# A change to a kernel

A Trainium2 kernel in raw Bass. Each change is traced through the code before it is run; then its result is given, and at the end why.

## The inputs

The reference program's inputs, by name, type and shape:

~~~text
x: float32 [2, 256, 64, 64]
L0_conv_w_qkv: float32 [768, 256]
L0_conv_w_proj: float32 [256, 256]
L1_conv_g_w: float32 [256, 256]
L1_conv_g_b: float32 [256]
L1_conv_theta_w: float32 [64, 64]
L1_conv_theta_b: float32 [64]
L1_conv_phi_w: float32 [64, 192]
L1_conv_phi_b: float32 [64]
L1_conv_W_w: float32 [256, 256]
L1_conv_W_b: float32 [256]
L1_conv_bn_gamma: float32 [256]
L1_conv_bn_beta: float32 [256]
L1_conv_bn_mean: float32 [256]
L1_conv_bn_var: float32 [256]
~~~

## The kernel

This version passes the check below. Parts that the changes do not touch are left out, as marked.

~~~python
from contextlib import ExitStack
import concourse.bass as bass
from concourse import mybir
ALU = mybir.AluOpType
ACT = mybir.ActivationFunctionType
AX = mybir.AxisListType
F32 = mybir.dt.float32
F16 = mybir.dt.float16
BF16 = mybir.dt.bfloat16
I32 = mybir.dt.int32
B, C, H, W = 2, 256, 64, 64
N = H * W
CT = C // 128
HEADS, D = 8, 32
G = 4
NG = HEADS // G
CH = 512
NC = N // CH
JT = N // 128
CM = C // 4
M = N // 4
MT = M // 128
LP = G * CH // 128
EPS = 1e-5
QS = 16.0
MW = 1024.0
MW1 = 256.0
SCORE1 = 1.0 / (QS * QS)
PS = 1024.0
WS = 256.0
YS = 1.0 / (QS * WS)
# ... lines 32 to 43 stand in the diff
    return 1 if k <= 2 else 2 if k <= 4 else k - 2
# ... lines 45 to 63 stand in the diff
    with ExitStack() as root:
        used = {}
        def unique(name):
            used[name] = used.get(name, 0) + 1
            return name if used[name] == 1 else f"{name}_{used[name]}"
        def sb(ctx, name, shape, dt=F32):
            return ctx.enter_context(nc.sbuf_tensor(unique(name), shape, dt))
        def sem(ctx, name):
            return ctx.enter_context(nc.semaphore(unique(name)))
        scores6 = root.enter_context(nc.psum_tensor("scores6", [128, 6 * CH], F32))
        bank = [scores6[:, i * 3 * CH:(i + 1) * 3 * CH] for i in range(2)]
        buf = [scores6[:, i * 2 * CH:(i + 1) * 2 * CH] for i in range(NBUF)]
        psOL = root.enter_context(nc.psum_tensor("psOL", [128, 2 * CH], F32))
        psO, psL = psOL[:, 0:CH], psOL[:, CH:2 * CH]
        def slot(i):
            return scores6[:, (i % 6) * CH:(i % 6 + 1) * CH]
        wq_sb = sb(root, "wq_sb", [128, CT, 3 * C])
        wp_sb = sb(root, "wp_sb", [128, CT, C])
        cw = [sb(root, f"cw_{n}", [128, CT, CM + CM + C], F16) for n in ("hi", "lo")]
        col = sb(root, "col", [128, CT, 8])
        tb_sb = sb(root, "tb_sb", [CM, 2])
        sA = sb(root, "sA", [128, CT, 4])
        epsc = sb(root, "epsc", [128, 1])
        ident = sb(root, "ident", [128, 128])
        ones = sb(root, "ones", [128, D])
# ... lines 89 to 95 stand in the diff
            with nc.Block() as block:
                @block.gpsimd
                def _(pool):
                    for s in sems[0::5]:
                        pool.sem_clear(s)
                @block.vector
                def _(dve):
                    for s in sems[1::5]:
                        dve.sem_clear(s)
                @block.scalar
                def _(act):
                    for s in sems[2::5]:
                        act.sem_clear(s)
                @block.tensor
                def _(pe):
                    for s in sems[3::5]:
                        pe.sem_clear(s)
                @block.sync
                def _(sp):
                    for s in sems[4::5]:
                        sp.sem_clear(s)
        with ExitStack() as ctx:
# ... lines 118 to 123 left out
            s_sq = sem(ctx, "s_sq")
# ... lines 125 to 133 left out
            with nc.Block() as block:
                @block.sync
                def _(sp):
                    for dst, src in loads:
                        sp.dma_start(dst, src).then_inc(s_w, 16)
                    sp.wait_ge(s_zero, 2)
                    for dst, src in small:
                        sp.dma_start(dst, src).then_inc(s_w, 16)
                    sp.wait_ge(s_w, 16 * (len(loads) + len(small)))
                @block.gpsimd
                def _(pool):
                    nc.gpsimd.memset(ident[:], 0.0).then_inc(s_id, 1)
                    pool.wait_ge(s_id, 1)
                    nc.gpsimd.affine_select(out=ident[:], in_=ident[:], compare_op=ALU.not_equal, fill=1.0,
                                            base=0, pattern=[[-1, 128]], channel_multiplier=1).then_inc(s_id, 1)
                    pool.wait_ge(s_id, 2)
                @block.vector
                def _(dve):
# ... lines 152 to 156 left out
                    for h in range(G):
                        last = nc.vector.memset(heads[h * D:(h + 1) * D, h * D:(h + 1) * D], 1.0)
# ... lines 159 to 167 left out
                    nc.vector.reciprocal(sA[:, :, 1], sA[:, :, 0]).then_inc(s_bn, 1)
                    dve.wait_ge(s_sq, 1)
                    nc.vector.tensor_tensor(sA[:, :, 1], sA[:, :, 0], col[:, :, 2], ALU.mult).then_inc(s_bn, 1)
                    nc.vector.tensor_tensor(col[:, :, 6], col[:, :, 1], col[:, :, 4], ALU.subtract).then_inc(s_bn, 1)
                    dve.wait_ge(s_bn, 4)
                    nc.vector.tensor_tensor(col[:, :, 7], col[:, :, 6], sA[:, :, 1], ALU.mult).then_inc(s_bn, 1)
                    dve.wait_ge(s_bn, 5)
                    nc.vector.tensor_tensor(sA[:, :, 2], col[:, :, 7], col[:, :, 3], ALU.add).then_inc(s_bn, 1)
                    nc.vector.tensor_scalar(sA[:, :, 3], sA[:, :, 1], 1.0 / (PS * QS), None, ALU.mult).then_inc(s_bn, 1)
                    dve.wait_ge(s_bn, 7)
                @block.scalar
                def _(act):
                    act.wait_ge(s_w, 16 * (len(loads) + len(small)))
                    nc.scalar.activation(cw[0][:], cw32[:], ACT.Copy, scale=WS).then_inc(s_cw, 1)
                    act.wait_ge(s_bn, 2)
                    nc.scalar.activation(sA[:, :, 0], sA[:, :, 1], ACT.Sqrt).then_inc(s_sq, 1)
# ... lines 184 to 201 stand in the diff
                        s_st = sem(c2, "s_st")
                        s_sq = sem(c2, "s_sqr")
                        s_nm = sem(c2, "s_nm")
                        s_nx = sem(c2, "s_nx")
# ... lines 206 to 212 stand in the diff
                            def _(pe):
                                def norms(u):
                                    pe.wait_ge(s_sq, u + 1)
                                    if u >= 2:
                                        pe.wait_ge(s_nx, u - 1)
                                    nc.tensor.matmul((psO, psL)[u % 2], heads[:], sq[u % 2][:], start=True, stop=True
                                                     ).then_inc(s_nm, 1)
                                for u in range(NU):
                                    k, c = divmod(u, NC)
                                    if u >= 6:
                                        pe.wait_ge(s_ev, u - 5)
                                    if g == 0 and k == 0:
                                        pe.wait_ge(s_x[c], 16)
                                    for t in range(CT):
                                        w = wq_sb[:, t, k * C + g * 128:k * C + (g + 1) * 128]
                                        last = nc.tensor.matmul(slot(u), w, X[:, t, c * CH:(c + 1) * CH],
# ... lines 229 to 232 left out
                                for q in range(JT // 4):
                                    if q >= 6:
                                        pe.wait_ge(s_ve, q - 5)
                                    else:
                                        pe.wait_ge(s_ev, NU + q - 5)
                                    for r in range(4):
                                        j = 4 * q + r
                                        for t in range(CT):
                                            last = nc.tensor.matmul(
                                                slot(NU + q)[:, r * 128:(r + 1) * 128], X[:, t, j * 128:(j + 1) * 128],
                                                wq_sb[:, t, 2 * C + g * 128:2 * C + (g + 1) * 128],
                                                start=(t == 0), stop=(t == CT - 1))
                                    last.then_inc(s_vm, 1)
                                    if q < 2:
                                        norms(NU - 2 + q)
                                    if q == 3:
                                        pe.wait_ge(s_b, 2)
                                        nc.tensor.transpose(psO[0:1, 0:128], bound[:, 2:3], ident[:, :]).then_inc(s_nm, 1)
                            @block.scalar
# ... lines 252 to 265 stand in the diff
                                    nc.scalar.copy(V[:, 4 * q:4 * q + 4, :].rearrange("p j n -> p (j n)"), slot(NU + q)
                                                   ).then_inc(s_ve, 1)
                            @block.vector
                            def _(dve):
                                def largest(u):
                                    dve.wait_ge(s_nm, u + 1)
# ... lines 272 to 281 stand in the diff
                                largest(NU - 2)
                                largest(NU - 1)
                                dve.wait_ge(s_nx, NU)
                                nc.vector.tensor_reduce(bound[:, 0:2], nmax[:].rearrange("p (k c) -> p k c", k=2),
                                                        AX.X, ALU.max).then_inc(s_b, 1)
                                dve.wait_ge(s_b, 1)
                                nc.vector.tensor_tensor(bound[:, 2:3], bound[:, 0:1], bound[:, 1:2], ALU.mult
                                                        ).then_inc(s_b, 1)
# ... lines 290 to 296 stand in the diff
                                    if q:
                                        dve.wait_ge(s_ve, q)
# ... lines 299 to 389 stand in the diff
                        s_ready = sem(c2, "s_ready")
                        s_exp = sem(c2, "s_exp")
                        s_pv = sem(c2, "s_pv")
                        s_add = sem(c2, "s_add")
                        s_sum = sem(c2, "s_sum")
                        s_o_free = sem(c2, "s_o_free")
                        s_l_free = sem(c2, "s_l_free")
                        s_out = sem(c2, "s_out")
                        s_inv = sem(c2, "s_inv")
                        s_r = sem(c2, "s_ri")
# ... lines 400 to 416 stand in the diff
                                        last = nc.tensor.matmul(psO[h * D:(h + 1) * D, :],
                                                                V[:, j, h * D:(h + 1) * D],
# ... lines 419 to 508 stand in the diff
                                            dve.wait_ge(s_add, (c + 1) * ADDS + n - (sum_of(n) != sum_of(n - 1)))
                                            old = acc[:, sum_of(n)]
                                        nc.vector.tensor_tensor(acc[:, sum_of(n)], old, new, ALU.add).then_inc(s_add, 1)
                                        if n == ADDS // 2 and not first:
                                            dve.wait_ge(s_out, 16 * (c + 1))
                                            nc.vector.reciprocal(Ls[:, g, bass.ds(c - 1, 1), :],
                                                                 Ls[:, g, bass.ds(c - 1, 1), :]).then_inc(s_inv, 1)
                                chunk(0, True)
                                with dve.Fori(1, NC) as c:
# ... lines 518 to 532 stand in the diff
                s_ww = sem(ctx, "s_ww")
                Yh = sb(ctx, "Yh", [128, CT, N], F16)
                Yl = sb(ctx, "Yl", [128, CT, N], F16)
                s_yh = sem(ctx, "s_yh")
                s_yl = sem(ctx, "s_yl")
                s_rec = sem(ctx, "s_rec")
                s_mm = sem(ctx, "s_mm1")
                s_ev = sem(ctx, "s_ev1")
                with ExitStack() as c2:
                    R = sb(c2, "R", [128, CT, N])
# ... lines 543 to 545 left out
                    with nc.Block() as block:
                        @block.sync
                        def _(sp):
                            def spread(c):
                                cs = slice(c * CH, (c + 1) * CH)
# ... lines 551 to 567 left out
                        def _(dve):
                            def normalise(c):
                                cs = slice(c * CH, (c + 1) * CH)
# ... lines 571 to 573 left out
                            def low(u):
                                c, t = divmod(u, CT)
                                cs = slice(c * CH, (c + 1) * CH)
# ... lines 577 to 583 left out
                            for u in range(NC * CT):
# ... lines 585 to 587 left out
                                cs = slice(c * CH, (c + 1) * CH)
# ... lines 589 to 596 left out
                        def _(act):
                            for u in range(NC * CT):
                                c, t = divmod(u, CT)
                                act.wait_ge(s_ev, u + 1)
                                nc.scalar.activation(Yh[:, t, c * CH:(c + 1) * CH], X[:, t, c * CH:(c + 1) * CH],
                                                     ACT.Copy, scale=QS).then_inc(s_yh, 1)
# ... lines 603 to 616 left out
                TB = sb(ctx, "TB", [128, N], F16)
                PA = sb(ctx, "PA", [128, M], F16)
                PB = sb(ctx, "PB", [128, M], F16)
# ... lines 620 to 622 left out
                with ExitStack() as c2:
# ... lines 624 to 632 left out
                    UN = 4
                    with nc.Block() as block:
                        @block.gpsimd
                        def _(pool):
                            nc.gpsimd.memset(TB[CM:128, :].bitcast(F32), 0.0).then_inc(s_pad, 1)
                            nc.gpsimd.memset(PB[CM:128, :].bitcast(F32), 0.0).then_inc(s_pad, 1)
                            pool.wait_ge(s_pad, 2)
                            nc.gpsimd.memset(PB[CM:CM + 1, :], MW1).then_inc(s_pad, 1)
                            pool.wait_ge(s_pad, 3)
# ... lines 642 to 710 left out
                        def _(sp):
                            sp.wait_ge(s_hi, NC)
                            sp.dma_start(TB[0:CM, :], TA[0:CM, :]).then_inc(s_cp, 16)
                            sp.wait_ge(s_hi, NC + 1)
                            sp.dma_start(PA[CM:128, :], PA[0:CM, :]).then_inc(s_cp, 16)
                            sp.wait_ge(s_cp, 32)
# ... lines 717 to 756 left out
                        def _(pool):
                            for i in range(JT):
                                pool.wait_ge(s_mx, i + 1)
                                nc.gpsimd.tensor_scalar(m16[:, i:i + 1], mx[:, i:i + 1], -SCORE1, None, ALU.mult
                                                        ).then_inc(s_m16, 1)
                                pool.wait_ge(s_m16, i + 1)
                                nc.gpsimd.tensor_copy(stat[:, 0, i:i + 1], m16[:, i:i + 1]).then_inc(s_mb, 1)
# ... lines 764 to 780 left out
                            def scores(c, p, k):
                                o = NE * p + k
                                for r in range(SZ[k]):
                                    m = slice((3 * k + r) * 128, (3 * k + r + 1) * 128)
                                    dst = bank[o % 2][:, r * CH:(r + 1) * CH]
                                    nc.tensor.matmul(dst, PA[:, m], TA[:, bass.ds(c * CH, CH)], start=True, stop=False)
                                    last = nc.tensor.matmul(dst, PB[:, m], TB[:, bass.ds(c * CH, CH)],
                                                            start=False, stop=True)
                                last.then_inc(s_s, 1)
# ... lines 790 to 944 left out
~~~

## The check

Each version is built for the chip and then run in the instruction-level simulator with its race detector on. The run must end, and the outputs must be finite and agree with the reference within bounds. A version can fail by a data race, a semaphore race, a deadlock, NaN or inf, wrong values, a read of memory that it has not written, or a refusal by the build. The simulator fills memory that was never written with NaN and refuses most reads of bytes that still belong to an earlier tile.

## Change 1, to the kernel above

~~~diff
--- before.py
+++ after.py
@@ -32,12 +32,9 @@
 LIMIT = 60.0
 SCORE = 1.0 / (QS * QS * float(D) ** 0.5)
 RING = 4
-SIZES = ([2, 2] * 15 + [2, 1, 1]) * 2
 NBUF = 3
-NOPS = len(SIZES)
-UNITS = JT * G
-STARTS = [sum(SIZES[:o]) for o in range(NOPS)]
-SUM_PE = [9, 20, 31]
+LAG = 2
+SUM_PE = [7, 15, 23, 31]
 SUM_V = [j for j in range(JT) if j not in SUM_PE]
 def adds_through(j):
     k = sum(1 for t in SUM_V if t <= j)
@@ -45,19 +42,11 @@
 ADDS = adds_through(JT - 1)
 def sum_of(n):
     return n % 2 if n < 2 else (n + ADDS) % 2
-DONE_BY = [next(o for o in range(NOPS) if STARTS[o] + SIZES[o] >= G * (j + 1)) for j in range(JT)]
-VALUES_AT = [d + 1 for d in DONE_BY]
-SUMS_AT = [DONE_BY[j] + 2 for j in SUM_PE]
-ACC_AT = [NOPS + 1, NOPS + 3]
-O_AT, L_AT = 3, 8
-WORK = [(at, "values", j) for j, at in enumerate(VALUES_AT)]
-WORK += [(at, "sums", j) for j, at in zip(SUM_PE, SUMS_AT)]
-WORK += [(at, "acc", k) for k, at in enumerate(ACC_AT)]
-TAIL = max(at for at, _, _ in WORK) + 1 - NOPS
-ORDER = sorted((w for w in WORK if w[1] != "values"), key=lambda w: w[0])
-FIRST_SUM, LAST_SUM = ORDER[0][1:], ORDER[-1][1:]
-assert all(at >= DONE_BY[j] for at, what, j in WORK if what != "acc") and FIRST_SUM[0] == "sums"
-assert NOPS % NBUF == 0 and sum(SIZES) == UNITS and SUM_V[:4] == [0, 1, 2, 3]
+NSUM = len(SUM_PE) + 2
+ACC_AFTER = [JT + 1, JT + 2]
+O_AT, L_AT = 3, 9
+TERMS = [(0, 0), (0, 1), (1, 0)]
+assert SUM_V[:4] == [0, 1, 2, 3] and JT % RING == 0
 def conv_seq(nc, x, wqkv, wproj, gw, tw, pw, ww, vectors, biases, out, r_dram, r1_dram):
     x_v = x.rearrange("b (t p) n -> b p t n", p=128)
     out_v = out.rearrange("b (t p) n -> b p t n", p=128)
@@ -89,7 +78,7 @@
         X = sb(root, "X", [128, CT, N])
         O = sb(root, "O", [128, CT, N])
         heads = sb(root, "heads", [128, 128], BF16)
-        safe = sb(root, "safe", [1, 1], I32)
+        safe = sb(root, "safe", [1, NG], I32)
         L = sb(root, "L", [128, CH])
         Ls = sb(root, "Ls", [128, NG, NC, LP])
         def end_phase(ctx, sems):
@@ -184,18 +173,16 @@
             end_phase(ctx, [s_cw, s_w, s_zero, s_id, s_sq, s_bn, s_hd])
         def layer0(b):
             with ExitStack() as ctx:
-                Qst = sb(ctx, "Qst", [128, G, N], F16)
-                Kst = sb(ctx, "Kst", [128, G, N], F16)
+                Q = sb(ctx, "Q", [128, 2, N], F16)
+                K = sb(ctx, "K", [128, 2, N], F16)
                 V = sb(ctx, "V", [128, JT, G * D])
+                QK = (Q, K)
                 s_x = [sem(ctx, f"s_x{c}") for c in range(NC)]
-                s_pad = sem(ctx, "s_pad")
                 s_mm = sem(ctx, "s_mm")
                 s_ev = sem(ctx, "s_ev")
                 s_hi = sem(ctx, "s_hi")
                 for g in range(NG):
                     with ExitStack() as c2:
-                        hi = [sb(c2, f"hi{k}", [128, N], F16) for k in range(2)]
-                        lo = [sb(c2, f"lo{k}", [128, N], F16) for k in range(2)]
                         sq = [sb(c2, f"sq{k}", [128, CH], BF16) for k in range(2)]
                         nmax = sb(c2, "nmax", [128, 2 * NC])
                         bound = sb(c2, "bound", [128, 4])
@@ -206,7 +193,6 @@
                         s_vm = sem(c2, "s_vm")
                         s_ve = sem(c2, "s_ve")
                         s_b = sem(c2, "s_b")
-                        s_z = sem(c2, "s_z")
                         NU = 2 * NC
                         with nc.Block() as block:
                             @block.tensor
@@ -252,14 +238,13 @@
                             def _(act):
                                 for u in range(NU):
                                     k, c = divmod(u, NC)
+                                    cs = slice(c * CH, (c + 1) * CH)
                                     act.wait_ge(s_mm, u + 1)
-                                    nc.scalar.activation(hi[k][:, c * CH:(c + 1) * CH], slot(u), ACT.Copy,
-                                                         scale=QS).then_inc(s_hi, 1)
+                                    nc.scalar.activation(QK[k][:, 0, cs], slot(u), ACT.Copy, scale=QS).then_inc(s_hi, 1)
                                     if u >= 2:
                                         act.wait_ge(s_nm, u - 1)
                                     act.wait_ge(s_hi, u + 1)
-                                    nc.scalar.activation(sq[u % 2][:], hi[k][:, c * CH:(c + 1) * CH], ACT.Square
-                                                         ).then_inc(s_sq, 1)
+                                    nc.scalar.activation(sq[u % 2][:], QK[k][:, 0, cs], ACT.Square).then_inc(s_sq, 1)
                                 for q in range(1, JT // 4, 2):
                                     act.wait_ge(s_vm, q + 1)
                                     act.wait_ge(s_ve, q)
@@ -272,10 +257,10 @@
                                     nc.vector.tensor_reduce(nmax[:, u:u + 1], (psO, psL)[u % 2], AX.X, ALU.max).then_inc(s_nx, 1)
                                 for u in range(NU):
                                     k, c = divmod(u, NC)
+                                    cs = slice(c * CH, (c + 1) * CH)
                                     dve.wait_ge(s_hi, u + 1)
                                     nc.vector.scalar_tensor_tensor(
-                                        out=lo[k][:, c * CH:(c + 1) * CH], in0=slot(u), scalar=QS,
-                                        in1=hi[k][:, c * CH:(c + 1) * CH],
+                                        out=QK[k][:, 1, cs], in0=slot(u), scalar=QS, in1=QK[k][:, 0, cs],
                                         op0=ALU.mult, op1=ALU.subtract).then_inc(s_ev, 1)
                                     if u >= 2:
                                         largest(u - 2)
@@ -290,7 +275,7 @@
                                 dve.wait_ge(s_nm, NU + 1)
                                 nc.vector.tensor_reduce(bound[0:1, 3:4], psO[0:1, 0:128], AX.X, ALU.max).then_inc(s_b, 1)
                                 dve.wait_ge(s_b, 3)
-                                nc.vector.tensor_scalar(safe[:], bound[0:1, 3:4], (LIMIT / SCORE) ** 2, None, ALU.is_le
+                                nc.vector.tensor_scalar(safe[:, g:g + 1], bound[0:1, 3:4], (LIMIT / SCORE) ** 2, None, ALU.is_le
                                                         ).then_inc(s_b, 1)
                                 for q in range(0, JT // 4, 2):
                                     dve.wait_ge(s_vm, q + 1)
@@ -299,91 +284,16 @@
                                     nc.vector.tensor_copy(V[:, 4 * q:4 * q + 4, :].rearrange("p j n -> p (j n)"), slot(NU + q)
                                                           ).then_inc(s_ve, 1)
                                 dve.wait_ge(s_b, 4)
-                            @block.gpsimd
-                            def _(pool):
-                                if g:
-                                    nc.gpsimd.memset(Qst[96:97, :, :], 0.0).then_inc(s_z, 1)
-                                else:
-                                    nc.gpsimd.memset(Qst[96:128, :, :].bitcast(F32), 0.0).then_inc(s_z, 1)
-                                    nc.gpsimd.memset(Kst[96:128, :, :].bitcast(F32), 0.0).then_inc(s_pad, 1)
-                                    pool.wait_ge(s_pad, 1)
-                                    nc.gpsimd.memset(Kst[96:97, :, :], MW).then_inc(s_pad, 1)
-                                    pool.wait_ge(s_pad, 2)
-                                pool.wait_ge(s_z, 1)
                             @block.sync
                             def _(sp):
                                 if g == 0:
                                     for c in range(NC):
                                         sp.dma_start(X[:, :, c * CH:(c + 1) * CH], x_v[b, :, :, c * CH:(c + 1) * CH]
                                                      ).then_inc(s_x[c], 16)
-                                n = 0
                                 if g:
                                     sp.dma_start(Ls[:, g - 1, NC - 1, :], L[0:128:D, :]).then_inc(s_st, 16)
-                                    n += 16
-                                for k, dst, parts in ((0, Qst, (hi[0], lo[0], hi[0])), (1, Kst, (hi[1], hi[1], lo[1]))):
-                                    sp.wait_ge(s_ev, NC * (k + 1))
-                                    for h in range(G):
-                                        for r, part in enumerate(parts):
-                                            sp.dma_start(dst[r * D:(r + 1) * D, h, :],
-                                                         part[h * D:(h + 1) * D, :]).then_inc(s_st, 16)
-                                            n += 16
-                                sp.wait_ge(s_st, n)
-                        end_phase(c2, s_x + [s_pad, s_mm, s_ev, s_hi, s_st, s_sq, s_nm, s_nx, s_vm, s_ve, s_b, s_z])
-                    known_safe = nc.values_load(safe[0:1, 0:1], min_val=0, max_val=1)
-                    with ExitStack() as c2, nc.If(known_safe < 1):
-                        mp = sb(c2, "mp", [128, G, JT, 3])
-                        mcol = sb(c2, "mcol", [128, G * JT])
-                        mrow = sb(c2, "mrow", [128, 128], F16)
-                        s_s = sem(c2, "s_s")
-                        s_m = sem(c2, "s_m")
-                        s_t = sem(c2, "s_t")
-                        s_r = sem(c2, "s_r")
-                        parts = [(0, 3), (3, 6), (6, 8)]
-                        n_it = G * len(parts)
-                        with nc.Block() as block:
-                            @block.gpsimd
-                            def _(pool):
-                                pool.sem_inc(s_m, 2)
-                            @block.tensor
-                            def _(pe):
-                                with pe.Fori(0, JT) as it:
-                                    for h in range(G):
-                                        for k, (c0, c1) in enumerate(parts):
-                                            o = h * 3 + k
-                                            pe.wait_ge(s_m, it * n_it + o + 1)
-                                            for c in range(c0, c1):
-                                                last = nc.tensor.matmul(
-                                                    bank[o % 2][:, (c - c0) * CH:(c - c0 + 1) * CH],
-                                                    Qst[0:96, h, bass.ds(it * 128, 128)],
-                                                    Kst[0:96, h, c * CH:(c + 1) * CH], start=True, stop=True)
-                                            last.then_inc(s_s, 1)
-                                pe.wait_ge(s_t, 1)
-                                nc.tensor.transpose(psL[:, 0:128], mcol[:, :], ident[:, :]).then_inc(s_s, 1)
-                            @block.vector
-                            def _(dve):
-                                with dve.Fori(0, JT) as it:
-                                    for h in range(G):
-                                        for k, (c0, c1) in enumerate(parts):
-                                            o = h * 3 + k
-                                            dve.wait_ge(s_s, it * n_it + o + 1)
-                                            nc.vector.tensor_reduce(
-                                                mp[:, h, bass.ds(it, 1), k], bank[o % 2][:, 0:(c1 - c0) * CH],
-                                                AX.X, ALU.max).then_inc(s_m, 1)
-                                dve.wait_ge(s_m, 2 + JT * n_it)
-                                nc.vector.tensor_reduce(mcol[:, :], mp[:].rearrange("p h i k -> p (h i) k"),
-                                                        AX.X, ALU.max).then_inc(s_t, 1)
-                                dve.wait_ge(s_t, 1)
-                            @block.scalar
-                            def _(act):
-                                act.wait_ge(s_s, JT * n_it + 1)
-                                nc.scalar.mul(mrow[:, :], psL[:, 0:128], -1.0 / MW).then_inc(s_t, 1)
-                            @block.sync
-                            def _(sp):
-                                sp.wait_ge(s_t, 2)
-                                for h in range(G):
-                                    sp.dma_start(Qst[96:97, h, :], mrow[h * JT:(h + 1) * JT, :]).then_inc(s_r, 16)
-                                sp.wait_ge(s_r, 16 * G)
-                        end_phase(c2, [s_s, s_m, s_t, s_r])
+                                    sp.wait_ge(s_st, 16)
+                        end_phase(c2, s_x + [s_mm, s_ev, s_hi, s_st, s_sq, s_nm, s_nx, s_vm, s_ve, s_b])
                     with ExitStack() as c2:
                         P = sb(c2, "P", [128, RING * G, CH])
                         acc = sb(c2, "acc", [128, 2, G, CH])
@@ -400,17 +310,19 @@
                         with nc.Block() as block:
                             @block.tensor
                             def _(pe):
-                                def scores(before, o, c):
-                                    if before is not None:
-                                        pe.wait_ge(s_exp, before)
-                                    for k in range(SIZES[o]):
-                                        j, h = divmod(STARTS[o] + k, G)
-                                        last = nc.tensor.matmul(buf[o % NBUF][:, k * CH:(k + 1) * CH],
-                                                                Kst[:, h, j * 128:(j + 1) * 128],
-                                                                Qst[:, h, bass.ds(c * CH, CH)], start=True, stop=True)
+                                def scores(c, j):
+                                    cs = slice(c * CH, (c + 1) * CH)
+                                    for n, (kp, qp) in enumerate(TERMS):
+                                        for h in range(G):
+                                            rows = slice(h * D, (h + 1) * D)
+                                            dst = buf[(2 * (c * JT + j) + h // 2) % NBUF]
+                                            last = nc.tensor.matmul(dst[:, (h % 2) * CH:(h % 2 + 1) * CH],
+                                                                    K[rows, kp, j * 128:(j + 1) * 128],
+                                                                    Q[rows, qp, cs], start=(n == 0), stop=(n == 2))
                                     last.then_inc(s_ready, 1)
-                                def values(c, j):
-                                    pe.wait_ge(s_exp, c * NOPS + DONE_BY[j] + 1)
+                                def values(c, j, waits):
+                                    if waits:
+                                        pe.wait_ge(s_exp, c * 2 * JT + 2 * j + 2)
                                     if j == 0:
                                         pe.wait_ge(s_o_free, c + 1)
                                     for h in range(G):
@@ -419,90 +331,83 @@
                                                                 P[:, (j % RING) * G + h, :],
                                                                 start=(j == 0), stop=(j == JT - 1))
                                     last.then_inc(s_pv, 1)
-                                def row_sums(c, what, j):
-                                    if (what, j) == FIRST_SUM:
+                                def direct_sums(c, j):
+                                    if j == SUM_PE[0]:
                                         pe.wait_ge(s_l_free, c + 1)
-                                    if what == "acc":
-                                        pe.wait_ge(s_add, (c + 2) * ADDS - 1 + j)
                                     for h in range(G):
-                                        src = acc[:, j, h, :] if what == "acc" else P[:, (j % RING) * G + h, :]
-                                        last = nc.tensor.matmul(psL[h * D:(h + 1) * D, :], ones[:], src,
-                                                                start=(what, j) == FIRST_SUM,
-                                                                stop=(what, j) == LAST_SUM)
+                                        last = nc.tensor.matmul(psL[h * D:(h + 1) * D, :], ones[:],
+                                                                P[:, (j % RING) * G + h, :],
+                                                                start=(j == SUM_PE[0]), stop=False)
                                     last.then_inc(s_sum, 1)
-                                def work(c, at):
-                                    for when, what, j in WORK:
-                                        if when == at:
-                                            values(c, j) if what == "values" else row_sums(c, what, j)
-                                def inside(c, last):
-                                    for o in range(TAIL, NOPS + TAIL):
-                                        if o + NBUF < NOPS:
-                                            scores(c * NOPS + o + 1, o + NBUF, c)
-                                        elif not last:
-                                            scores(c * NOPS + o + 1, o + NBUF - NOPS, c + 1)
-                                        work(c, o)
-                                        if o >= NOPS and not last:
-                                            work(c + 1, o - NOPS)
-                                for o in range(NBUF):
-                                    scores(None, o, 0)
-                                for o in range(TAIL):
-                                    scores(o + 1, o + NBUF, 0)
-                                    work(0, o)
-                                with pe.Fori(0, NC - 1) as c:
-                                    inside(c, False)
-                                inside(NC - 1, True)
+                                def flush(c, k):
+                                    pe.wait_ge(s_add, (c + 2) * ADDS - 1 + k)
+                                    for h in range(G):
+                                        last = nc.tensor.matmul(psL[h * D:(h + 1) * D, :], ones[:], acc[:, k, h, :],
+                                                                start=False, stop=(k == 1))
+                                    last.then_inc(s_sum, 1)
+                                for n in range(LAG):
+                                    if n:
+                                        pe.wait_ge(s_exp, 2 * n - 1)
+                                    scores(0, n)
+                                for n in range(NC * JT + max(ACC_AFTER) - JT + 1):
+                                    c, i = divmod(n, JT)
+                                    if n + LAG < NC * JT:
+                                        pe.wait_ge(s_exp, 2 * (n + LAG) - 1)
+                                        scores(*divmod(n + LAG, JT))
+                                    if n < NC * JT:
+                                        values(c, i, n + LAG >= NC * JT)
+                                        if i in SUM_PE:
+                                            direct_sums(c, i)
+                                    if n >= JT and i + JT in ACC_AFTER:
+                                        flush(c - 1, ACC_AFTER.index(i + JT))
                             @block.scalar
                             def _(act):
                                 def output_out(c):
                                     act.wait_ge(s_pv, RING + (c + 1) * JT)
-                                    nc.scalar.copy(O[:, g, bass.ds(c * CH, CH)], psO).then_inc(s_o_free, 1)
+                                    nc.scalar.copy(O[:, g, c * CH:(c + 1) * CH], psO).then_inc(s_o_free, 1)
                                 def sums_out(c):
-                                    act.wait_ge(s_sum, (c + 2) * len(ORDER))
+                                    act.wait_ge(s_sum, (c + 2) * NSUM)
                                     act.wait_ge(s_out, 16 * (c + 1))
                                     nc.scalar.copy(L[:], psL).then_inc(s_l_free, 1)
-                                def chunk(c, first):
-                                    for o in range(NOPS):
-                                        if o == O_AT and not first:
+                                def chunk(c):
+                                    for o in range(2 * JT):
+                                        if o == O_AT and c:
                                             output_out(c - 1)
-                                        if o == L_AT and not first:
+                                        if o == L_AT and c:
                                             sums_out(c - 1)
-                                        act.wait_ge(s_ready, c * NOPS + o + 1)
-                                        u0 = STARTS[o]
-                                        j0, j1 = u0 // G, (u0 + SIZES[o] - 1) // G
-                                        if j0 != j1 or u0 % G == 0:
-                                            act.wait_ge(s_pv, c * JT + j1 + 1)
-                                            before = (j1 - RING) % JT
+                                        j, pair = divmod(o, 2)
+                                        act.wait_ge(s_ready, c * JT + j + 1)
+                                        if pair == 0:
+                                            act.wait_ge(s_pv, c * JT + j + 1)
+                                            before = (j - RING) % JT
                                             if before in SUM_PE:
-                                                n = ORDER.index((SUMS_AT[SUM_PE.index(before)], "sums", before)) + 1
-                                                act.wait_ge(s_sum, (c + (j1 >= RING)) * len(ORDER) + n)
-                                            if j1 >= RING:
-                                                act.wait_ge(s_add, (c + 1) * ADDS + adds_through(j1 - RING))
+                                                act.wait_ge(s_sum, (c + (j >= RING)) * NSUM + SUM_PE.index(before) + 1)
+                                            if j >= RING:
+                                                act.wait_ge(s_add, (c + 1) * ADDS + adds_through(j - RING))
                                             else:
-                                                act.wait_ge(s_add, c * ADDS + adds_through(j1 - RING + JT))
-                                        r = u0 % (RING * G)
-                                        s3 = buf[o % NBUF][:, 0:SIZES[o] * CH].rearrange("p (u n) -> p u n", n=CH)
-                                        nc.scalar.activation(P[:, r:r + SIZES[o], :], s3, ACT.Exp,
-                                                             scale=SCORE).then_inc(s_exp, 1)
-                                chunk(0, True)
-                                with act.Fori(1, NC) as c:
-                                    chunk(c, False)
+                                                act.wait_ge(s_add, c * ADDS + adds_through(j - RING + JT))
+                                        r = (j % RING) * G + 2 * pair
+                                        s3 = buf[(2 * JT * c + o) % NBUF].rearrange("p (u n) -> p u n", n=CH)
+                                        nc.scalar.activation(P[:, r:r + 2, :], s3, ACT.Exp, scale=SCORE).then_inc(s_exp, 1)
+                                for c in range(NC):
+                                    chunk(c)
                                 output_out(NC - 1)
                                 sums_out(NC - 1)
                             @block.vector
                             def _(dve):
                                 dve.sem_inc(s_pv, RING)
                                 dve.sem_inc(s_add, ADDS)
-                                dve.sem_inc(s_sum, len(ORDER))
+                                dve.sem_inc(s_sum, NSUM)
                                 dve.sem_inc(s_o_free, 1)
                                 dve.sem_inc(s_l_free, 1)
                                 dve.sem_inc(s_out, 16)
                                 def chunk(c, first):
                                     for n in range(ADDS):
                                         j = SUM_V[2 * n + 1] if n < 2 else SUM_V[n + 2]
-                                        dve.wait_ge(s_exp, c * NOPS + DONE_BY[j] + 1)
+                                        dve.wait_ge(s_exp, c * 2 * JT + 2 * j + 2)
                                         new = P[:, (j % RING) * G:(j % RING + 1) * G, :]
                                         if n < 2:
-                                            dve.wait_ge(s_sum, c * len(ORDER) + ORDER.index((ACC_AT[n], "acc", n)) + 1)
+                                            dve.wait_ge(s_sum, c * NSUM + len(SUM_PE) + n + 1)
                                             j0 = SUM_V[2 * n]
                                             old = P[:, (j0 % RING) * G:(j0 % RING + 1) * G, :]
                                         else:
@@ -518,15 +423,127 @@
                                     chunk(c, False)
                             @block.sync
                             def _(sp):
-                                with sp.Fori(0, NC - 1) as c:
+                                def sums_home(c):
                                     sp.wait_ge(s_l_free, c + 2)
                                     sp.dma_start(Ls[:, g, bass.ds(c, 1), :], L[0:128:D, :]).then_inc(s_out, 16)
                                     sp.wait_ge(s_inv, c + 1)
                                     sp.dma_start(r_dram[b, g * G:(g + 1) * G, bass.ds(c * CH, CH)],
                                                  Ls[:, g, bass.ds(c, 1), :]).then_inc(s_r, 16)
+                                with sp.Fori(0, NC - 1) as c:
+                                    sums_home(c)
                                 sp.wait_ge(s_l_free, NC + 1)
                                 sp.wait_ge(s_r, 16 * (NC - 1))
                         end_phase(c2, [s_ready, s_exp, s_pv, s_add, s_sum, s_o_free, s_l_free, s_out, s_inv, s_r])
+                    known_safe = nc.values_load(safe[0:1, g:g + 1], min_val=0, max_val=1)
+                    with ExitStack() as c2, nc.If(known_safe < 1):
+                        Qst = sb(c2, "Qst", [128, N], F16)
+                        Kst = sb(c2, "Kst", [128, N], F16)
+                        Pg = sb(c2, "Pg", [128, 2, CH])
+                        rec = sb(c2, "rec", [128, CH])
+                        mp = sb(c2, "mp", [128, JT, 2])
+                        mcol = sb(c2, "mcol", [128, JT])
+                        mrow = sb(c2, "mrow", [JT, 128], F16)
+                        one = sb(c2, "one", [128, JT])
+                        s_st = sem(c2, "s_gst")
+                        s_set = sem(c2, "s_gset")
+                        s_s = sem(c2, "s_gs")
+                        s_m = sem(c2, "s_gm")
+                        s_t = sem(c2, "s_gt")
+                        s_p = sem(c2, "s_gp")
+                        s_o = sem(c2, "s_go")
+                        s_rec = sem(c2, "s_grec")
+                        for h in range(G):
+                            rows = slice(h * D, (h + 1) * D)
+                            with nc.Block() as block:
+                                @block.gpsimd
+                                def _(pool):
+                                    pool.sem_inc(s_m, 1)
+                                @block.vector
+                                def _(dve):
+                                    nc.vector.memset(Qst[96:128, :], 0.0)
+                                    nc.vector.memset(Kst[96:128, :], 0.0).then_inc(s_set, 1)
+                                    dve.wait_ge(s_set, 1)
+                                    nc.vector.memset(Kst[96:97, :], MW)
+                                    nc.vector.memset(L[:], 1.0)
+                                    nc.vector.memset(Ls[:, g, NC - 1, :], 1.0)
+                                    nc.vector.memset(one[:], 1.0).then_inc(s_set, 1)
+                                    with dve.Fori(0, JT) as it:
+                                        for k in range(2):
+                                            dve.wait_ge(s_s, it * 2 + k + 1)
+                                            nc.vector.tensor_reduce(mp[:, bass.ds(it, 1), k], scores6[:, 0:4 * CH],
+                                                                    AX.X, ALU.max).then_inc(s_m, 1)
+                                    dve.wait_ge(s_m, 2 * JT + 1)
+                                    nc.vector.tensor_reduce(mcol[:, :], mp[:], AX.X, ALU.max).then_inc(s_t, 1)
+                                @block.tensor
+                                def _(pe):
+                                    pe.wait_ge(s_set, 2)
+                                    pe.wait_ge(s_st, 16 * 7)
+                                    with pe.Fori(0, JT) as it:
+                                        for k in range(2):
+                                            pe.wait_ge(s_m, it * 2 + k + 1)
+                                            for c in range(4):
+                                                last = nc.tensor.matmul(
+                                                    scores6[:, c * CH:(c + 1) * CH], Qst[0:96, bass.ds(it * 128, 128)],
+                                                    Kst[0:96, (4 * k + c) * CH:(4 * k + c + 1) * CH], start=True, stop=True)
+                                            last.then_inc(s_s, 1)
+                                    pe.wait_ge(s_t, 1)
+                                    nc.tensor.transpose(psL[0:JT, 0:128], mcol[:, :], ident[:, :]).then_inc(s_t, 1)
+                                @block.scalar
+                                def _(act):
+                                    act.wait_ge(s_t, 2)
+                                    nc.scalar.mul(mrow[:, :], psL[0:JT, 0:128], -1.0 / MW).then_inc(s_t, 1)
+                                @block.sync
+                                def _(sp):
+                                    for dst, parts in ((Qst, ((Q, 0), (Q, 1), (Q, 0))), (Kst, ((K, 0), (K, 0), (K, 1)))):
+                                        for r, (src, part) in enumerate(parts):
+                                            sp.dma_start(dst[r * D:(r + 1) * D, :], src[rows, part, :]).then_inc(s_st, 16)
+                                    sp.wait_ge(s_set, 2)
+                                    sp.dma_start(r_dram[b, g * G + h, :].rearrange("(p n) -> p n", p=128), one[:]
+                                                 ).then_inc(s_st, 16)
+                                    sp.wait_ge(s_t, 3)
+                                    sp.dma_start(Qst[96:97, :], mrow[:, :]).then_inc(s_st, 16)
+                                    sp.wait_ge(s_st, 16 * 8)
+                            end_phase(c2, [s_st, s_set, s_s, s_m, s_t])
+                            with nc.Block() as block:
+                                @block.gpsimd
+                                def _(pool):
+                                    pool.sem_inc(s_t, 2)
+                                    pool.sem_inc(s_p, 2)
+                                @block.tensor
+                                def _(pe):
+                                    with pe.Fori(0, NC) as c:
+                                        for j in range(JT):
+                                            pe.wait_ge(s_p, c * JT + j + 1)
+                                            nc.tensor.matmul(scores6[:, (j % 2) * CH:(j % 2 + 1) * CH],
+                                                             Kst[:, j * 128:(j + 1) * 128],
+                                                             Qst[:, bass.ds(c * CH, CH)], start=True, stop=True
+                                                             ).then_inc(s_s, 1)
+                                            pe.wait_ge(s_p, c * JT + j + 3)
+                                            if j == 0:
+                                                pe.wait_ge(s_o, c + 1)
+                                            nc.tensor.matmul(psO[rows, :], V[:, j, rows], Pg[:, j % 2, :],
+                                                             start=(j == 0), stop=(j == JT - 1))
+                                            nc.tensor.matmul(psL[rows, :], ones[:], Pg[:, j % 2, :],
+                                                             start=(j == 0), stop=(j == JT - 1)).then_inc(s_t, 1)
+                                @block.scalar
+                                def _(act):
+                                    with act.Fori(0, NC) as c:
+                                        for j in range(JT):
+                                            act.wait_ge(s_s, c * JT + j + 1)
+                                            act.wait_ge(s_t, c * JT + j + 1)
+                                            nc.scalar.activation(Pg[:, j % 2, :], scores6[:, (j % 2) * CH:(j % 2 + 1) * CH],
+                                                                 ACT.Exp, scale=SCORE).then_inc(s_p, 1)
+                                @block.vector
+                                def _(dve):
+                                    dve.sem_inc(s_o, 1)
+                                    with dve.Fori(0, NC) as c:
+                                        dve.wait_ge(s_t, (c + 1) * JT + 2)
+                                        nc.vector.reciprocal(rec[rows, :], psL[rows, :]).then_inc(s_rec, 1)
+                                        dve.wait_ge(s_rec, c + 1)
+                                        nc.vector.tensor_tensor(O[rows, g, bass.ds(c * CH, CH)], psO[rows, :], rec[rows, :],
+                                                                ALU.mult).then_inc(s_o, 1)
+                                    dve.wait_ge(s_o, NC + 1)
+                            end_phase(c2, [s_s, s_t, s_p, s_o, s_rec])
         def layer1(b):
             with ExitStack() as ctx:
                 ww_sb = sb(ctx, "ww_sb", [128, CT, C])
~~~

### Trace

**Step 1. The hunks in order.**
- Constants: the `SIZES`/`STARTS`/`DONE_BY`/`WORK` tables go. `LAG = 2`, four `SUM_PE` entries, `NSUM = 6`, `ACC_AFTER = [33, 34]`, `L_AT = 9` and `TERMS` arrive.
- `safe` becomes `[1, NG]`, one column per `g`.
- `Qst`/`Kst`/`hi`/`lo` become `Q`, `K` `[128, 2, N]` F16. `s_pad` and `s_z` go.
- Phase 1: ACT writes `QK[k][:, 0, cs]` and DVE writes `QK[k][:, 1, cs]`. The pool memsets, the stacking DMAs and the early `If` go.
- Main block, PE: `scores` is 12 matmuls with K=32, and the loop is fully unrolled.
- Main block, ACT: two exps per `j`. DVE changes only in counts, and SP's loop body only moves into `sums_home`.
- A new fallback `If` after the main block recomputes `O`, `r_dram` and `L` per head.

**Step 2. Phase 1: does a removed wait leave something unordered?** SP used to wait on `s_ev` and on the stacking DMAs. Those DMAs are gone, so no reader is left behind. `s_x[c]` is still waited on by PE for every `c`, and in `g = 1` the one `Ls` DMA is waited on by `sp.wait_ge(s_st, 16)`. All 16 `s_ev` counts are consumed by PE: `NU + q - 5` reaches 16 at q=5. Square reads `QK[k][:, 0, cs]` after `s_hi >= u+1`, and DVE does the same. No read of `Q` or `K` precedes its writer, because the main block comes after the phase.

**Step 3. Operands of `scores`.** `K[rows, kp, ...]` and `Q[rows, qp, cs]` start at partition 0, 32, 64 or 96. The Trainium skill's TensorE page allows those four row positions. The outputs are 512 fp32, one bank each. The PSUM page warns that different row tiles may not write one bank at the same time. At j=0, heads 0 and 1 use the two banks of buf 0, and heads 2 and 3 those of buf 1: four different banks. The later `TERMS` return to the same bank with the same row tile. `start=(n == 0)` clears only that head's bank, so no group clears another. The terms hi·hi, hi·lo and lo·hi equal the old stacked product. Legal, and the sum is right.

**Step 4. Buffer reuse.** `scores(m)` writes bufs 2m and 2m+1 mod 3, last read by exps 2m-3 and 2m-2, so it needs `s_exp >= 2m-1`.
- m=0: no wait. m=1: waits 1, for buf 2 and buf 0.
- In the loop, `2 * (n + LAG) - 1`: m=2 waits 3, m=33 waits 65, m=255 waits 509.

ACT may then be at exp 2m-1, in the remaining buffer, so no bank is shared. ACT indexes `2 * JT * c + o`, which is the same number as 2(c·JT+j)+pair. The P row `(j % RING) * G + 2 * pair` matches heads 2·pair and 2·pair+1.

**Step 5. Do `values` without a wait read P too early?** At trip n, PE has waited for 2n+3 exps, while `values` needs 2n+2. For n=254 and 255 no scores wait exists, but `waits` is then true and asks for 510 and 512. `direct_sums` follows on the same queue. Covered on all trips.

**Step 6. ADDS and sums.** `SUM_V` has 28 entries, so ADDS=26. `sum_of(2) = 0`, `sum_of(3) = 1`, and so on, with `sum_of(25) = 1`. At n=2 the add waits for `(c+1)*26 + 1`, which is add 0, the producer of acc 0. `flush(c, 0)` waits for (c+2)·26-1: initial 26, 26c from earlier chunks, 25 from this one, so adds 0..24 and acc 0 final. `flush(c, 1)` waits one more, acc 1 final.

The `s_sum` order per chunk is 7, 15, 23, 31, flush 0, flush 1. ACT at j=11 waits 6(c+1)+1, the first. At j=3 (before=31) it waits 6c+4, the fourth of chunk c-1. DVE waits 6c+5 and 6c+6 before rewriting acc. All of these agree with the initial `sem_inc` of 6.

**Step 7. Can the chunk boundary deadlock?** Take c=1.
- Trip 32: `scores(34)` waits 67 exps, local ops 0..2. Then `values(1, 0)` waits `s_o_free >= 2`, given by `output_out(0)` before op 3, which needs only `s_pv >= 36`, i.e. values through trip 31.
- Trip 33: `scores` needs ops 0..4. `flush(0, 0)` needs adds of chunk 0 only.
- Trip 34: needs ops 0..6. Op 6 (j=3) needs `s_sum >= 10`, direct sum 31, and all chunk-0 adds. Then flush 1.
- Trip 35: needs op 8 (j=4), which needs add 0 of chunk 1, which needs flush 0 from trip 33.
- Before op 9, `sums_out(0)` needs `s_sum >= 12`, which is flush 1 from trip 34, and the first `s_out` of 16.
- `direct_sums(1, 7)` waits `s_l_free >= 2`, given there.
- DVE at n=13 waits `s_out >= 32`, from the DMA after `sums_out(0)`.

No cycle. At the end, n=257 and 258 run both flushes of chunk 7 with c=8, and `sums_out(7)` waits 54 and 128: 6+48 and 16+7·16. Both are reached.

**Step 8. PSUM groups in psO and psL.** Each head writes its own quadrant. psL starts at j=7 after `s_l_free`, and both flushes accumulate before the next start. psO starts at j=0 after `s_o_free`. Groups close before ACT copies.

**Step 9. Fallback, first block.** Is row 96 of Kst ordered? The zero memset raises `s_set`, then `dve.wait_ge(s_set, 1)` precedes the `MW` memset. The memsets with no increment lie before `one`'s increment on VectorE, which the Trainium skill's PSUM page calls strict FIFO, and PE waits `s_set >= 2`. PE waits 16·7: six part loads and the `one` store, seven in all. The `s_m` credit of 1 serialises the four-bank reduce with the next matmuls; the final wait is 65. `mcol` [128, 32] transposes to `psL[0:32, 0:128]`. `s_t` climbs 1, 2, 3 by chained engines. `mrow` 32×128 fills 4096 elements of row 96, and SP waits all eight DMAs.

**Step 10. Fallback, second block.** `s_p` and `s_t` start at 2. Scores j waits j+1, so exp j-2 is done with that bank. PV j waits j+3, so exp j is done. Exp j waits `s_t >= j+1`, so Pg of j-2 is consumed. DVE waits (c+1)·32+2 and releases by `s_o`. `tensor_tensor` has one PSUM input and one SBUF input on the same rows. The semaphores reused by the next head are cleared in between.

**Step 11. State left by the fallback.** `r_dram`, `L` and `Ls[:, g, NC - 1, :]` are set to one, so a normalised `O` should stay unchanged. SP had waited `s_r` and `s_l_free`, so no earlier access to these is pending. The layer 1 lines that consume them are left out.

**Step 12. Overflow and space.** The main pass now runs before the test of `safe`, without a maximum. On a head whose bound exceeds 60, exp could reach inf before the fallback overwrites `O`. The printed lines do not show such an input, and on safe data the old shift row was zero as well. `Q` and `K` take 32 KiB in place of 64 KiB for `Qst` and `Kst`, and the fallback's tensors come after P and acc are released.

**Step 13. Weighing.** No fault was met. The riskiest new access is the row-tiled `scores` write into `buf`, closed by `pe.wait_ge(s_exp, 2 * (n + LAG) - 1)` and the one-bank-per-head indexing. The remaining doubt is overflow on unsafe data. The forecast is a pass.

Verdict before the run: it passes the check (chance of passing: 80 in 100).

### Result

The version passed the check. It also gave the right result on a Trainium2 chip.

## Why change 1 passed

A near version failed with a data race:

~~~text
RaceCondition: Single-core race (core 0)
WRITE(safe) without proper synchronization with prior op READ(safe) which is Pool_sequencer instruction #49, but this WRITE is only synchronized with Pool_sequencer instructions through #48.
Prior Instruction I-7196 :  PL TensorLoad out=[R[Pool_tmp_load_safe_7195]] in=[dt.int32@safe_set:[[1, 1], [1, 1]]] 
[cut]
~~~

From that version to this one (the hunks that bear on the fault; 4 others are left out):

~~~diff
--- before.py
+++ after.py
@@ -79,5 +79,5 @@
         O = sb(root, "O", [128, CT, N])
         heads = sb(root, "heads", [128, 128], BF16)
-        safe = sb(root, "safe", [1, 1], I32)
+        safe = sb(root, "safe", [1, NG], I32)
         L = sb(root, "L", [128, CH])
         Ls = sb(root, "Ls", [128, NG, NC, LP])
@@ -276,5 +276,5 @@
                                 nc.vector.tensor_reduce(bound[0:1, 3:4], psO[0:1, 0:128], AX.X, ALU.max).then_inc(s_b, 1)
                                 dve.wait_ge(s_b, 3)
-                                nc.vector.tensor_scalar(safe[:], bound[0:1, 3:4], (LIMIT / SCORE) ** 2, None, ALU.is_le
+                                nc.vector.tensor_scalar(safe[:, g:g + 1], bound[0:1, 3:4], (LIMIT / SCORE) ** 2, None, ALU.is_le
                                                         ).then_inc(s_b, 1)
                                 for q in range(0, JT // 4, 2):
@@ -435,5 +435,5 @@
                                 sp.wait_ge(s_r, 16 * (NC - 1))
                         end_phase(c2, [s_ready, s_exp, s_pv, s_add, s_sum, s_o_free, s_l_free, s_out, s_inv, s_r])
-                    known_safe = nc.values_load(safe[0:1, 0:1], min_val=0, max_val=1)
+                    known_safe = nc.values_load(safe[0:1, g:g + 1], min_val=0, max_val=1)
                     with ExitStack() as c2, nc.If(known_safe < 1):
                         Qst = sb(c2, "Qst", [128, N], F16)
~~~

The easiest place to break was `safe`, because the change moves its read. In the kernel before the change, `values_load` stood before the attention block. That block and its `end_phase`, with Pool's `sem_clear`, came between the read and the next `g`'s write, which is likely what ordered them.

Now the load comes after that `end_phase`. The skipped `If` gives no such boundary, and the next `g`'s first block goes on to DVE's `tensor_scalar` into `safe`. The Pool body of that block has also been removed.

The near version kept one element: it wrote `safe[:]` and loaded `safe[0:1, 0:1]`. Its message names `WRITE(safe)` against the Pool sequencer's `TensorLoad` I-7196, instruction #49, while the write is ordered only through #48. The message does not print the writer; likely it is the `tensor_scalar` of the next `g`.

The deciding rule is the message's: a write must be ordered after an earlier read of the same bytes. In this version `safe` is `[1, NG]`, and both lines use `safe[:, g:g + 1]` or `safe[0:1, g:g + 1]`. The write for g=1 therefore misses the element read for g=0. A column returns only for the next batch, after other blocks; the calls of `layer0` are not printed, so that part is likely. On the attention path, the `s_exp`, `s_sum` and `s_add` counts in the trace agree with the code.

The trace in hindsight. The trace still missed the place that most nearly failed: step 1 notes "one column per `g`", but no later step asks which write could overtake the moved load, and step 13 names `scores` as the riskiest access instead.

Steps 4 to 7 close the attention counts; recounted, 509, 510, 512, 54 and 128 hold. Step 9 leans on strict FIFO for memsets without an increment, which the Trainium skill states for queue order, not completion. Step 11 rests on left-out layer 1 lines. The result settles the overflow doubt of step 12 only for the tested inputs; no run printed shows the fallback being taken.

To carry over. When a flag read by a sequencer load is moved past the block that used to follow it, check what orders that load before the next iteration's write of the same bytes, or whether each iteration has its own element.
